# A change to a kernel

A Trainium2 kernel in raw Bass for eight cores. Each change is traced through the code before it is run; then its result is given, and at the end why.

## The inputs

From the reference program:

~~~python
kernel_name = 'mk_flamingo_gated_d1_seqx_r8_214b67'
~~~

The reference program's inputs, by name, type and shape, before any split over the cores:

~~~text
x: float32 [32, 64, 256]
ctx_2048: float32 [32, 64, 256]
g_xattn: float32 [1]
g_ffn: float32 [1]
L0_xattn_Wq: float32 [512, 64]
L0_xattn_Wkv: float32 [1024, 64]
L0_xattn_Wout: float32 [64, 512]
L0_xattn_bout: float32 [64]
L0_ffn_gate_w: float32 [8, 256]
L0_ffn_w1: float32 [8, 128, 256]
L0_ffn_w2: float32 [8, 256, 128]
L0_ffn_w3: float32 [8, 128, 256]
L0_ffn_ws1: float32 [128, 256]
L0_ffn_ws2: float32 [256, 128]
L0_ffn_ws3: float32 [128, 256]
~~~

## The kernel

This version passes the check below. Parts that the changes do not touch are left out, as marked.

~~~python
from contextlib import ExitStack
import numpy as np
import concourse.bass as bass
from concourse import mybir
F32 = mybir.dt.float32
F32R = mybir.dt.float32r
ALU = mybir.AluOpType
ACT = mybir.ActivationFunctionType
AX = mybir.AxisListType
CORES = 8
P = 128
B_ALL, C, N = 32, 64, 256
B = B_ALL // CORES
HEADS, DH = 8, 64
E_ROUTED, INTER = 8, 128
EXPERTS = E_ROUTED + 1
D = N
PAIRS = B // 2
TOK = B * C
JB = N // P
DB = D // P
EPS = 1e-5
LAG = 2
SECONDS_AFTER = {4: [0], 5: [1], 6: [2, 3], 7: [4], 8: [5, 6], 9: [7], 10: [8]}
SPLIT_AFTER = {4: [2], 5: [3, 4], 6: [5], 7: [6]}
ADDED_AFTER = {3: [0], 4: [1], 5: [2], 6: [3], 7: [4], 8: [5]}
LATE = EXPERTS - 2
EARLY = 4
BUSY = {"start": 18, "products": 3, "keys": 4, "tokens": 1}
G_BUFS = LAG + 1
SPLIT_IN = {1: [0], 2: [1], 3: [2], 4: [3], 5: [4, 5], 6: [6], 7: []}
LOW_IN = {1: [], 2: [0, 1], 3: [], 4: [2, 3], 5: [4, 5], 6: [], 7: [6]}
AT_ONCE = 1
W_COLS = 2 * DB * INTER + D
UC = C + 1
K_ID, K_EARLIER = 0, P
K_GATE = K_EARLIER + E_ROUTED ** 2
K_BO = K_GATE + 2
K_ROUTE = K_BO + 1
K_COLS = K_ROUTE + DB * E_ROUTED
HALF = HEADS // 2
HALVES, DUOS = 2 * B, 4 * B
LAST = B - 1
TURNS = range(1, HALVES)
STEP = C // 2
MAX_ROWS = C + STEP + 1
COLS = 64
GROUPS = [(0, 1, 2), (3, 4, 5), (6, 7)]
LAST_GROUPS = [(0, 1), (2, 3), (4,), (5,), (6,), (7,)]
NG = len(GROUPS)
LAST_BANKS = NG * LAST + len(LAST_GROUPS) - 2
RING_PAIRS = 3
def uses_in(n):
    scores, maxima, keys = -n % RING_PAIRS, (1 - n) % RING_PAIRS, (2 - n) % RING_PAIRS
    other = [("V", (n + 1) // 2, keys)] if n % 2 else [("Y", 0, keys)] if n == HALVES - 2 else []
    if n == 1:
        uses = [("S", 2 * n + 3, maxima), ("G", n + 2, keys), ("P", 2 * n + 1, scores), ("S", 2 * n + 4, maxima), *other, ("M", n + 1, scores)]
    elif n == HALVES - 1:
        uses = [("P", 2 * n, scores), ("X", 0, maxima), ("P", 2 * n + 1, scores)]
    else:
        uses = [("P", 2 * n, scores), ("G", n + 2, keys), ("S", 2 * n + 3, maxima), ("M", n + 1, maxima if n == HALVES - 2 else scores if other else keys)]
        uses += [*other, ("S", 2 * n + 4, maxima), ("P", 2 * n + 1, scores)]
    many = {"P": DUOS, "S": 2 * HALVES, "G": HALVES, "V": B, "M": HALVES, "Y": 1, "X": 1}
    return [((use, i), pair) for use, i, pair in uses if i < many[use] and (use, i) not in HEAD]
HEAD = {("G", 0): 0, ("S", 0): 1, ("S", 1): 2, ("G", 1): 0, ("P", 0): 1, ("M", 0): 2, ("S", 2): 0, ("P", 1): 1, ("S", 3): 2,
        ("G", 2): 0, ("M", 1): 1, ("S", 4): 1, ("P", 2): 2}
PAIRS_USED = [*HEAD.items()] + [use for n in TURNS for use in uses_in(n)]
RING, PAIR_OF = [[used[k] for used in PAIRS_USED] for k in range(2)]
RING_AT = {use: n for n, use in enumerate(RING)}
EARLIER = [max((m for m in range(n) if PAIR_OF[m] == PAIR_OF[n]), default=None) for n in range(len(RING))]
def groups_of(b):
    return GROUPS if b < LAST else LAST_GROUPS
def group_of(b, h):
    grp = [h in heads for heads in groups_of(b)].index(True)
    return groups_of(b)[grp], NG * b + grp
def normed(m):
    return m + 1 if m < NG * LAST else NG * LAST + LAST_GROUPS[m - NG * LAST][-1] + 1
def shape_constants():
    k = np.zeros((P, K_GATE), np.float32)
    k[:, K_ID:K_ID + P] = np.eye(P)
    k[:, K_EARLIER:K_GATE] = np.tri(E_ROUTED, k=-1).reshape(-1)
    return k
def need(eng, sem, value):
    if value > 0:
        eng.wait_ge(sem, value)
def build(nc, wqk, wvo, small, xc, xres, w_all, out):
    with ExitStack() as stack:
        def sb(name, shape, dt=F32):
            return stack.enter_context(nc.sbuf_tensor(name, shape, dt))
        def sem(name):
            return stack.enter_context(nc.semaphore(name))
        kst = sb("kst", [P, K_COLS])
        wqk_s = sb("wqk_s", [P, HEADS // 2, 2 * C])
        wvo_s = sb("wvo_s", [P, HEADS // 2, 2 * C])
        ident_r = sb("ident_r", [P, P], F32R)
# ... lines 96 to 99 left out
        nf = sb("nf", [P, HEADS, C])
        nh = sb("nh", [P, HEADS, C], F32R)
        nl = sb("nl", [P, HEADS, C], F32R)
        tg = sb("tg", [P, 2])
# ... lines 104 to 110 left out
        xc_s = sb("xc_s", [P, B, 2, N])
# ... lines 112 to 120 left out
        kh = [sb(f"kh{q}", [P, 2, N], F32R) for q in range(3)]
        kl = [sb(f"kl{q}", [P, 2, N], F32R) for q in range(3)]
        u = [sb(f"u{q}", [P, JB, HEADS, UC]) for q in range(2)]
        zeros = sb("zeros", [P, 1], F32R)
        nmax_first = sb("nmax_first", [P, JB, P], F32R)
        mx_first = sb("mx_first", [P, N], F32R)
        nmax = [sb(f"nmax{q}", [P, JB, P], F32R) for q in range(2)]
        mx = [sb(f"mx{q}", [P, N], F32R) for q in range(2)]
        ex = [sb(f"ex{q}", [P, 2, JB, N]) for q in range(4)]
# ... lines 130 to 132 left out
        xr = sb("xr", [P, PAIRS, D])
# ... lines 134 to 157 left out
        ring_banks = stack.enter_context(nc.psum_tensor("ring_banks", [P, RING_PAIRS, 2, 512], F32))
        pa_banks = stack.enter_context(nc.psum_tensor("pa_banks", [P, 2, 512], F32))
        pa = [pa_banks[:, t, :] for t in range(2)]
        phu = [ring_banks[:, 2, 0, :], ring_banks[:, 2, 1, :], ring_banks[:, 0, 1, :], ring_banks[:, 1, 1, :]]
        def gate_of(e):
            return phu[e % len(phu)][:, 0:TOK]
        def up_of(e):
            return phu[(e + (e == EXPERTS - 1)) % len(phu)][:, TOK:2 * TOK]
        def by_tokens(e):
            return phu[e].rearrange("p (t m i) -> p t m i", t=PAIRS, i=INTER)
        def by_pairs(t):
            return t.rearrange("p (t i) -> p t i", t=PAIRS)
        def gate_and_up(e):
            return [by_tokens(e)[:, :, m, :] for m in range(2)] if e < EARLY else [by_pairs(gate_of(e)), by_pairs(up_of(e))]
        py = [pa, [ring_banks[:, q, 0, :] for q in range(2)]]
        def result_of(e, t):
            return (phu[2 + t] if e == LATE else py[t][min(e, LATE) % 2])[:, 0:D]
        mprod = ring_banks[:, 2, :, 0:HEADS // 4 * C].rearrange("p i (k c) -> p i k c", c=C)
        nprod = pa_banks[:, :, 0:HEADS // 2 * C].rearrange("p o (k c) -> p o k c", c=C)
        wvo_in, small_in, x0_in, c0_in, xc1_in, xc_in, xr_in = (sem(f"{n}_in") for n in ("wvo", "small", "x0", "c0", "xc1", "xc", "xr"))
        wqk_in = [sem(f"wqk_in{i}") for i in range(2)]
        w_in = [sem(f"w_in{e}") for e in range(EXPERTS)]
        consts_done = sem("consts_done")
        zero_done = sem("zero_done")
        nothing_done = sem("nothing_done")
        mz_done = sem("mz_done")
# ... lines 184 to 188 left out
        ml_done = sem("ml_done")
        nprod_done = sem("nprod_done")
        nf_done = sem("nf_done")
        first_values = sem("first_values")
        nh_done = sem("nh_done")
        nl_done = sem("nl_done")
        sel_done = sem("sel_done")
# ... lines 196 to 204 left out
        ring_filled = sem("ring_filled")
        kh_done = sem("kh_done")
        kl_done = sem("kl_done")
        u_done = sem("u_done")
        max_done = sem("max_done")
        mi_done = sem("mi_done")
        first_maxima = sem("first_maxima")
        first_in = sem("first_in")
        exp_done = sem("exp_done")
        av_filled = sem("av_filled")
        rz_done = sem("rz_done")
# ... lines 216 to 220 left out
        res_done = sem("res_done")
# ... lines 222 to 227 left out
        xt_done = sem("xt_done")
# ... lines 229 to 255 left out
        out_done = sem("out_done")
        def rows_of(g):
            return slice(C * g, C * g + C)
        def ring_of(use, i):
            return ring_banks[:, PAIR_OF[RING_AT[use, i]], :, :]
        def filled(eng, use, i):
            eng.wait_ge(ring_filled, RING_AT[use, i] + 1)
        def turned_rows(t):
            return ring_banks[:, 0, 1, 0:D].rearrange("p (d i) -> p d i", i=P) if t < PAIRS - 1 else pa_banks[:, 0:DB, 0:P]
        def by_duos(t):
            return t[:, :, :].rearrange("r (i p g) c -> r p i (g c)", p=2, g=2)
        def by_halves(t):
            return t.rearrange("r p (i g) c -> r p i (g c)", g=2)
        def w1_of(w, m, db):
            return w[:, (m * DB + db) * INTER:(m * DB + db + 1) * INTER]
        def w13_of(w, db):
            return w[:, 0:2 * DB * INTER].rearrange("p (m d i) -> p d m i", m=2, i=INTER)[:, db, :, :]
        def split_of(e):
            return (glo_early, e + 1) if e < EARLY else (glo_done, e - EARLY + 1) if e < LATE else (glo_late, e - LATE + 1)
        def w2_of(w):
            return w[:, 2 * DB * INTER:]
        def sums_bank(m):
            return ring_banks[:, m - LAST_BANKS, 0, :] if m >= LAST_BANKS else pa[m % 2]
        def group_units(t, heads):
            return t[:, 0:len(heads) * JB * UC].rearrange("p (k c) -> p k c", c=UC)
        def sums_of(t):
            return pa[1][:, N:2 * N] if t == PAIRS - 1 else ring_of("Y", t)[:, 0, 0:N]
        def logits_of(t):
            return ring_banks[:, 1, 0, E_ROUTED * t:E_ROUTED * (t + 1)]
        first_rows = ring_banks[0:MAX_ROWS, 0, :, N:N + JB * C]
        ZEROS = 3 + 2
        SEL = 1 + 4
        block = stack.enter_context(nc.Block())
        @block.sync
        def _(sp):
            for i in range(2):
                sp.dma_start(wqk_s[:, 2 * i:2 * i + 2, :], wqk[:, 2 * i:2 * i + 2, :]).then_inc(wqk_in[i], 16)
            sp.wait_ge(c0_in, 16)
            sp.dma_start(wvo_s[:, :, :], wvo).then_inc(wvo_in, 16)
            sp.dma_start(kst[:, :], small).then_inc(small_in, 16)
            sp.dma_start(xc_s[:, 1, :, :], xc[:, 1, :, :]).then_inc(xc1_in, 16)
            sp.dma_start(xc_s[:, 2:B, :, :], xc[:, 2:B, :, :]).then_inc(xc_in, 16)
            sp.wait_ge(xc_in, 16)
            for e in range(EXPERTS):
                if e == 2:
                    sp.dma_start(xr[:, :, :], xres).then_inc(xr_in, 16)
                if e >= AT_ONCE:
                    sp.wait_ge(w_in[e - AT_ONCE], 16)
                sp.dma_start(w_raw[e][:, :], w_all[e, :, :]).then_inc(w_in[e], 16)
            for t in range(PAIRS):
                sp.wait_ge(y2_done[t], EXPERTS)
                sp.dma_start(out[:, t, :], x1[:, t, :]).then_inc(out_done, 16)
            sp.wait_ge(out_done, 16 * PAIRS)
        @block.tensor
        def _(pe):
            def keep_busy(times, banks):
                for _ in range(times):
                    pe.matmul(banks[0:1, 0, 0:N], zeros[:, :], zeros[:, :].broadcast_to([P, N]), start=True, stop=True)
# ... lines 314 to 320 left out
            def value_projections():
                pe.wait_ge(wvo_in, 16)
                for k in range(HEADS // 2):
                    for to in range(2):
                        for odd in range(2):
                            rows = rows_of(odd)
                            mm = pe.matmul(nprod[rows_of(to), odd, k, :], wvo_s[rows, k, 0:C], wvo_s[rows, k, C:2 * C], start=True, stop=True)
                mm.then_inc(nprod_done, 1)
            order = iter(RING)
            def ring(use, i):
                if (use, i) not in RING_AT:
                    return
                assert next(order) == (use, i)
                turn = RING_AT[use, i]
                if EARLIER[turn] is not None:
                    last, j = RING[EARLIER[turn]]
                    pe.wait_ge(*{"P": (exp_done, j + 1), "S": (max_done, j + 1), "G": (kl_done, j + 1), "V": (u_done, j + 1),
                                 "M": (mi_done, j + 1), "Y": (res_done, j + 1), "X": (xt_done, j + 1)}[last])
                product = {"P": duo_scores, "S": hi_scores, "G": keys, "V": values, "M": max_rows, "Y": turn_sums, "X": turn_tokens}[use]
                product(ring_of(use, i), i).then_inc(ring_filled, 1)
            def keys(banks, m):
                b, i = divmod(m, 2)
                if m == 0:
                    keep_busy(BUSY["products"], banks)
                if b == 0:
                    pe.wait_ge(mf_done, i + 1)
                    pe.wait_ge(c0_in, 16)
                    for p in range(2):
                        rows = rows_of(p)
                        heads = mf[rows, 2 * i:2 * i + 2, :].rearrange("r k c -> r (k c)")
                        mm = pe.matmul(banks[:, p, 0:N], heads, xc_s[rows, 0, 1, :], start=True, stop=True)
                    return mm
                pe.wait_ge(ml_done, 1)
                pe.wait_ge(ch_done, b)
                for step, (w, moving) in enumerate(((mh, ch), (ml, ch), (mh, cl))):
                    if step == 2:
                        pe.wait_ge(cl_done, b)
                    for p in range(2):
                        rows = rows_of(p)
                        heads = w[rows, 2 * i:2 * i + 2, :].rearrange("r k c -> r (k c)")
                        mm = pe.matmul(banks[:, p, 0:N], heads, moving[b][rows, :], start=(step == 0), stop=(step == 2))
                return mm
            def values(banks, b):
                pe.wait_ge(nh_done, 1)
                pe.wait_ge(cl_done, b)
                for step, (rows_t, w) in enumerate(((ch, nh), (cl, nh), (ch, nl))):
                    if step == 2:
                        pe.wait_ge(nl_done, 1)
                    for jb in range(JB):
                        rows = rows_of(jb)
                        mm = pe.matmul(banks[:, jb, :], rows_t[b][rows, P * jb:P * jb + P], w[rows, :, :].rearrange("r h c -> r (h c)"),
                                       start=(step == 0), stop=(step == 2))
                return mm
            def values_at_once():
                pe.wait_ge(nf_done, 1)
                for jb in range(JB):
                    rows = rows_of(jb)
                    mm = pe.matmul(pa[jb], xc_s[rows, 0, 1, P * jb:P * jb + P], nf[rows, :, :].rearrange("r h c -> r (h c)"), start=True, stop=True)
                mm.then_inc(first_values, 1)
            def hi_scores(banks, s):
                m, p = divmod(s, 2)
                b = m // 2
                if s == 0:
                    keep_busy(BUSY["keys"], banks)
                pe.wait_ge(kh_done, m + 1)
                pe.wait_ge(xh_done, b + 1)
                if s == 1:
                    pe.wait_ge(mf_done, 2)
                for ib in range(JB):
                    for g in range(2):
                        rows = rows_of(g)
                        mm = pe.matmul(banks[:, g, N * ib:N * ib + N], xh[b][rows, P * ib:P * ib + P], kh[m % 3][rows, p, :],
                                       start=(ib == 0), stop=(ib == JB - 1))
                return mm
            def turned_maxima(out, of):
                for ib in range(JB):
                    for s in range(2):
                        rows = rows_of(s)
                        mm = pe.matmul(out[:, s, C * ib:C * ib + C], of[rows, ib, 0:MAX_ROWS], ident_r[rows, C * s:C * s + C], start=True, stop=True)
                return mm
            def max_rows(banks, m):
                pe.wait_ge(max_done, 2 * (m + 1))
                return turned_maxima(banks[0:MAX_ROWS, :, 0:JB * C], nmax[m % 2])
            def first_max_rows():
                pe.wait_ge(max_done, 1)
                pe.wait_ge(kh_done, 2)
                pe.wait_ge(consts_done, 1)
                pe.wait_ge(zero_done, ZEROS)
                turned_maxima(first_rows, nmax_first).then_inc(first_maxima, 1)
            def duo_products(banks, d):
                m, p = divmod(d, 2)
                b = m // 2
                pe.wait_ge(kl_done, m + 1)
                pe.wait_ge(xl_done, b + 1)
                for step, (w, moving) in enumerate(((kh, xh), (kl, xh), (kh, xl))):
                    for jb in range(JB):
                        for g in range(2):
                            rows = rows_of(g)
                            pe.matmul(banks[:, g, N * jb:N * jb + N], w[m % 3][rows, p, P * jb:P * jb + P], moving[b][rows, :],
                                      start=(step == 0 and jb == 0), stop=False)
            def duo_scores(banks, d):
                m, p = divmod(d, 2)
                if d not in (0, 2):
                    duo_products(banks, d)
                if d == 0:
                    pe.wait_ge(sel_done, SEL)
                    pe.wait_ge(first_in, 1)
                else:
                    pe.wait_ge(mi_done, m + 1)
                rows_in = mx_first if d == 0 else mx[m % 2]
                for g in range(2):
                    rows = rows_of(g)
                    mm = pe.matmul(banks[:, g, :].rearrange("j (b i) -> j b i", i=N), sel[rows, p, :],
                                   rows_in[rows, :].unsqueeze(1).broadcast_to([C, JB, N]), start=False, stop=True)
                return mm
            def weighted(d):
                if not 0 <= d < DUOS:
                    return
                b, k = divmod(d, 4)
                pe.wait_ge(exp_done, d + 1)
                if k == 0:
                    pe.wait_ge(u_done, b + 1)
                for g in range(2):
                    h = 2 * k + g
                    heads, m = group_of(b, h)
                    if h == heads[0] and 2 <= m < LAST_BANKS:
                        pe.wait_ge(norm_done, normed(m - 2))
                    units = group_units(sums_bank(m), heads)
                    for ib in range(JB):
                        for jb in range(JB):
                            for q in range(0, P, COLS):
                                mm = pe.matmul(units[q:q + COLS, JB * heads.index(h) + ib, :], ex[d % 4][:, g, jb, P * ib + q:P * ib + q + COLS], u[b % 2][:, jb, h, :],
                                               start=(jb == 0), stop=(jb == JB - 1))
                    mm.then_inc(av_filled, 1)
            def turn_sums(banks, t):
                for p in range(2):
                    pe.wait_ge(acc_done[p], t + 1)
                for ib in range(JB):
                    mm = pe.transpose(sums_of(t)[:, P * ib:P * ib + P], acc[t][:, ib, :, :].rearrange("p b c -> p (b c)"), kst[:, K_ID:K_ID + P])
                return mm
            def residual_tokens(t):
                pe.wait_ge(xr_done, 1)
                pe.wait_ge(norm_done, normed(LAST_BANKS - 2))
                pe.matmul(sums_of(t), kst[:, K_ID:K_ID + P], xr[:, t, :], start=True, stop=False)
# ... lines 465 to 478 left out
            def route(t):
                pe.wait_ge(xt_done, t + 1)
                for db in range(DB):
                    gate_t = kst[:, K_ROUTE + E_ROUTED * db:K_ROUTE + E_ROUTED * (db + 1)]
                    mm = pe.matmul(logits_of(t), xt[:, db, P * t:P * t + P], gate_t, start=(db == 0), stop=(db == DB - 1))
                return mm
# ... lines 485 to 497 left out
            def turn_hidden(e):
                pe.wait_ge(g_done, e + 1)
                for t in range(PAIRS):
                    mm = pe.transpose(phu[e][:, P * t:P * t + P], g[e % G_BUFS][:, P * t:P * t + P], kst[:, K_ID:K_ID + P])
                mm.then_inc(hidden_turned, 1)
# ... lines 503 to 523 left out
            ring("S", 1)
            ring("G", 1)
            value_projections()
            first_max_rows()
            pe.wait_ge(max_done, 1)
            duo_products(ring_of("P", 0), 0)
            ring("P", 0)
            values_at_once()
            ring("M", 0)
            ring("S", 2)
            ring("P", 1)
            ring("S", 3)
            ring("G", 2)
            weighted(0)
            ring("M", 1)
            pe.wait_ge(max_done, 4)
            duo_products(ring_of("P", 2), 2)
            ring("S", 4)
            ring("P", 2)
            for n in TURNS:
                if n > 1:
                    ring("P", 2 * n)
                if n == 1:
                    ring("S", 2 * n + 3)
                    weighted(1)
                    ring("G", n + 2)
                    ring("P", 2 * n + 1)
                    ring("S", 2 * n + 4)
# ... lines 552 to 606 left out
        def _(act):
            def context_high(b):
                act.wait_ge(*((xc1_in, 16) if b == 1 else (xc_in, 16)))
                act.activation(ch[b][:, :], xc_s[:, b, 1, :], ACT.Copy).then_inc(ch_done, 1)
            def key_weights(i):
                act.wait_ge(mprod_done, i + 1)
                act.activation(mf[:, 2 * i:2 * i + 2, :], mprod[:, i, :, :], ACT.Copy).then_inc(mf_done, 1)
            def value_weights():
                act.wait_ge(nprod_done, 1)
                act.activation(by_duos(nf), by_halves(nprod), ACT.Copy).then_inc(nf_done, 1)
            def keys_high(m):
                if not 0 <= m < HALVES:
                    return
                filled(act, "G", m)
                act.activation(kh[m % 3][:, :, :], ring_of("G", m)[:, :, 0:N], ACT.Copy).then_inc(kh_done, 1)
            def max_in(m):
                if not 0 <= m < HALVES:
                    return
                filled(act, "M", m)
                if m < 2:
                    act.wait_ge(mz_done, m + 2)
                act.activation(mx[m % 2][0:MAX_ROWS, :].rearrange("r (b s i) -> r b s i", s=2, i=C),
                               ring_of("M", m)[0:MAX_ROWS, :, 0:JB * C].rearrange("r s (b i) -> r b s i", i=C), ACT.Copy).then_inc(mi_done, 1)
            def first_max_in():
                act.wait_ge(first_maxima, 1)
                act.wait_ge(mz_done, 1)
                act.activation(mx_first[0:MAX_ROWS, :].rearrange("r (b s i) -> r b s i", s=2, i=C),
                               first_rows.rearrange("r s (b i) -> r b s i", i=C), ACT.Copy).then_inc(first_in, 1)
            def expo(d):
                if not 0 <= d < DUOS:
                    return
                filled(act, "P", d)
                need(act, av_filled, 2 * (d - 4) + 2)
                act.activation(ex[d % 4][:, :, :, :].rearrange("j g b i -> j g (b i)"), ring_of("P", d), ACT.Exp).then_inc(exp_done, 1)
            def values_out(b):
                if b >= B:
                    return
                if b == 0:
                    act.wait_ge(first_values, 1)
                else:
                    filled(act, "V", b)
                need(act, av_filled, HEADS * (b - 1))
                act.wait_ge(tanh_done, 1)
                act.activation(u[b % 2][:, :, :, 0:C], (pa_banks[:, :, :] if b == 0 else ring_of("V", b)).rearrange("p b (h c) -> p b h c", c=C), ACT.Copy, scale=tg[:, 0:1]).then_inc(u_done, 1)
            def weights_high(e):
                act.wait_ge(w_in[e], 16)
                act.activation(w_hi[e][:, :], w_raw[e][:, :], ACT.Copy).then_inc(wh_done, 1)
            def turned_high(t):
                if t < PAIRS - 1:
# ... lines 656 to 661 left out
            def turned(t):
                act.wait_ge(xtl_done, DB * (t + 1))
                act.activation(xt[:, :, P * t:P * t + P], turned_rows(t), ACT.Copy).then_inc(xt_done, 1)
            act.dma_start(xc_s[:, 0, 0, :], xc[:, 0, 0, :]).then_inc(x0_in, 16)
            act.dma_start(xc_s[:, 0, 1, :], xc[:, 0, 1, :]).then_inc(c0_in, 16)
            key_weights(0)
            key_weights(1)
            keys_high(0)
            act.wait_ge(mf_done, 2)
            act.activation(mh[:, :, :], mf[:, :, :], ACT.Copy).then_inc(mh_done, 1)
            keys_high(1)
            value_weights()
            first_max_in()
            act.wait_ge(small_in, 16)
            act.activation(tg[:, :], kst[:, K_GATE:K_GATE + 2], ACT.Tanh).then_inc(tanh_done, 1)
            expo(0)
            max_in(0)
            context_high(1)
            values_out(0)
            expo(1)
            keys_high(2)
            max_in(1)
            act.wait_ge(nf_done, 1)
            act.activation(nh[:, :, :], nf[:, :, :], ACT.Copy).then_inc(nh_done, 1)
            for n in TURNS:
                expo(2 * n)
# ... lines 688 to 711 left out
            def tanh_half(e):
                act.wait_ge(*((hu_filled, e + 1) if e < EXPERTS - 1 else (gate_filled, 1)))
                need(act, hs_done, e - 1)
                act.activation(by_pairs(th[e % 2][:, :]), gate_and_up(e)[0], ACT.Tanh, scale=0.5).then_inc(th_done, 1)
            def hidden_high(e):
                act.wait_ge(*((hidden_turned, e + 1) if e < EARLY else (g_done, e + 1)))
                need(act, y2_filled[1], e - G_BUFS + 1)
                act.activation(gh[e % G_BUFS][:, :], phu[e][:, 0:TOK] if e < EARLY else g[e % G_BUFS][:, :], ACT.Copy).then_inc(ghi_done, 1)
            def result_out(e):
                act.wait_ge(y2_filled[1], e + 1)
                act.wait_ge(comb_done, 1)
                need(act, y2_done[1], e - 1)
                act.activation(ys[e % 2][:, :], result_of(e, 1), ACT.Copy, scale=comb[:, 1, e:e + 1]).then_inc(ys_done, 1)
# ... lines 725 to 742 left out
            result_out(LATE)
        @block.vector
        def _(dve):
            for t in (nmax_first, *nmax):
                dve.memset(t[:, :, :].bitcast(F32), 0.0).then_inc(zero_done, 1)
            for q in range(2):
                dve.memset(u[q][:, :, :, C:UC], 1.0).then_inc(zero_done, 1)
            def stats(b):
                dve.wait_ge(*((x0_in, 16) if b == 0 else (xc1_in, 16) if b == 1 else (xc_in, 16)))
                dve.bn_stats(bn6[:, b, :], xc_s[:, b, 0, :]).then_inc(bn_done, 1)
            def aggregate(b):
                dve.wait_ge(bn_done, b + 1)
                dve.bn_aggr(mv[:, b, :], bn6[:, b, :]).then_inc(stats_done, 1)
            def norm_high(b):
                dve.wait_ge(rstd_done, min(b + 1, 3))
                dve.tensor_scalar(xh[b][:, :], xc_s[:, b, 0, :], mv[:, b, 0:1], rstd[:, b:b + 1], ALU.subtract, ALU.mult).then_inc(xh_done, 1)
            def norm_full(b):
                dve.tensor_scalar(xn[b][:, :], xc_s[:, b, 0, :], mv[:, b, 0:1], rstd[:, b:b + 1], ALU.subtract, ALU.mult).then_inc(xn_done, 1)
            def keys_low(m):
                if not 0 <= m < HALVES:
                    return
                if m == 1:
                    dve.wait_ge(first_in, 1)
                dve.wait_ge(kh_done, m + 1)
                dve.tensor_tensor(kl[m % 3][:, :, :], ring_of("G", m)[:, :, 0:N], kh[m % 3][:, :, :].bitcast(F32), ALU.subtract).then_inc(kl_done, 1)
            def maxima(s):
                if not 0 <= s < 2 * HALVES:
                    return
                m, p = divmod(s, 2)
                filled(dve, "S", s)
                to = nmax_first if s == 0 else nmax[m % 2]
                columns = to[:, :, :].rearrange("i b (g p c) -> i g b p c", p=2, c=STEP)[:, :, :, p, 0]
                dve.tensor_reduce(columns, ring_of("S", s).rearrange("i g (b j) -> i g b j", j=N), AX.X, ALU.max, negate=True).then_inc(max_done, 1)
            def denominators(b, grp):
                heads, m = groups_of(b)[grp], NG * b + grp
                dve.wait_ge(av_filled, HEADS * b + heads[-1] + 1)
                at = JB * heads[0]
                dve.reciprocal(rz[:, b, at:at + JB * len(heads)], group_units(sums_bank(m), heads)[:, :, C]).then_inc(rz_done, 1)
# ... lines 781 to 813 left out
            def residual(t):
                filled(dve, "Y", t)
                dve.wait_ge(xr_done, 1)
                dve.tensor_tensor(x1[:, t, :], sums_of(t), xr[:, t, :], ALU.add).then_inc(res_done, 1)
# ... lines 818 to 840 left out
            def logits_out():
                dve.wait_ge(ring_filled, len(RING) + 3)
                dve.tensor_copy(logit[:, :, :].rearrange("p t e -> p (t e)"), ring_banks[:, 1, 0, 0:PAIRS * E_ROUTED]).then_inc(lg_done, 1)
# ... lines 844 to 898 left out
            def hidden_gate(e):
                dve.wait_ge(th_done, e + 1)
                dve.scalar_tensor_tensor(out=by_pairs(hs[e % 2][:, :]), in0=by_pairs(th[e % 2][:, :]), scalar=1.0, in1=gate_and_up(e)[0],
                                         op0=ALU.add, op1=ALU.mult).then_inc(hs_done, 1)
# ... lines 903 to 909 left out
            def hidden_low_early(e):
                dve.wait_ge(ghi_done, e + 1)
                dve.tensor_tensor(gl[e % G_BUFS][:, :], phu[e][:, 0:TOK], gh[e % G_BUFS][:, :].bitcast(F32), ALU.subtract).then_inc(glo_early, 1)
            def add_expert(e, t):
                dve.wait_ge(y2_filled[t], e + 1)
                need(dve, y2_done[t], e)
                dve.scalar_tensor_tensor(out=x1[:, t, :], in0=result_of(e, t), scalar=comb[:, t, e:e + 1], in1=x1[:, t, :],
                                         op0=ALU.mult, op1=ALU.add).then_inc(y2_done[t], 1)
            def over_experts(t):
                return t[:, :].unsqueeze(2).broadcast_to([P, PAIRS, E_ROUTED])
            def hidden_low_late(e):
                dve.wait_ge(ghi_done, e + 1)
                dve.tensor_tensor(gl[e % G_BUFS][:, :], g[e % G_BUFS][:, :], gh[e % G_BUFS][:, :].bitcast(F32), ALU.subtract).then_inc(glo_late, 1)
# ... lines 923 to 974 left out
        def _(pool):
            pool.memset(zeros[:, :].bitcast(F32), 0.0).then_inc(nothing_done, 1)
            pool.memset(minus_half[:, :], -0.5).then_inc(ve_done, 1)
            pool.memset(eps[:, :], EPS).then_inc(ve_done, 1)
            for t in (mx_first, *mx):
                pool.memset(t[:, :].bitcast(F32), 0.0).then_inc(mz_done, 1)
            pool.memset(sel[:, :, :].bitcast(F32), 0.0).then_inc(sel_done, 1)
            pool.wait_ge(sel_done, 1)
            for r in range(4):
                pool.memset(sel[STEP * r:STEP * r + 1, r % 2, :].bitcast(F32), 1.0).then_inc(sel_done, 1)
            pool.wait_ge(sel_done, SEL)
            pool.wait_ge(ve_done, 2)
            def rstd_of(bs, at):
                pool.wait_ge(stats_done, bs.stop)
                pool.tensor_tensor(ve[:, bs], mv[:, bs, 1], eps[:, bs], ALU.add).then_inc(ve_done, 1)
                pool.wait_ge(ve_done, at + 2)
                pool.tensor_tensor(rstd[:, bs], ve[:, bs], minus_half[:, bs], ALU.pow).then_inc(rstd_done, 1)
            def context_low(b):
                pool.wait_ge(ch_done, b)
                pool.tensor_tensor(cl[b][:, :], xc_s[:, b, 1, :], ch[b][:, :].bitcast(F32), ALU.subtract).then_inc(cl_done, 1)
            def x_low(b):
                pool.wait_ge(xn_done, b + 1)
                pool.wait_ge(xh_done, b + 1)
                pool.tensor_tensor(xl[b][:, :], xn[b][:, :], xh[b][:, :].bitcast(F32), ALU.subtract).then_inc(xl_done, 1)
            def weights_low(e):
                pool.wait_ge(wh_done, e + 1)
                pool.tensor_tensor(w_lo[e][:, :], w_raw[e][:, :], w_hi[e][:, :].bitcast(F32), ALU.subtract).then_inc(wl_done, 1)
# ... lines 1002 to 1013 left out
            def residual_x():
                pool.wait_ge(xr_in, 16)
                pool.wait_ge(tg_done, 1)
                pool.tensor_tensor(xr[:, :, :].rearrange("p t d -> p (t d)"), xr[:, :, :].rearrange("p t d -> p (t d)"),
                                   tgb[:, :].broadcast_to([P, PAIRS * D]), ALU.add).then_inc(xr_done, 1)
            def token_rstd(t):
                pool.wait_ge(statt_done, t + 1)
                pool.tensor_tensor(vet[:, t:t + 1], mvt[:, t, 1:2], eps[:, 0:1], ALU.add).then_inc(vet_done, 1)
                pool.wait_ge(vet_done, t + 1)
                pool.tensor_tensor(rstdt[:, t:t + 1], vet[:, t:t + 1], minus_half[:, 0:1], ALU.pow).then_inc(rstdt_done, 1)
            rstd_of(slice(0, 1), 1)
            x_low(0)
            pool.wait_ge(small_in, 16)
            pool.tensor_scalar(ident_r[:, :], kst[:, K_ID:K_ID + P], 1.0, None, ALU.mult).then_inc(consts_done, 1)
            pool.wait_ge(mh_done, 1)
            pool.tensor_tensor(ml[:, :, :], mf[:, :, :], mh[:, :, :].bitcast(F32), ALU.subtract).then_inc(ml_done, 1)
            context_low(1)
            rstd_of(slice(1, 2), 2)
# ... lines 1032 to 1061 left out
            def hidden_low(e):
                pool.wait_ge(ghi_done, e + 1)
                need(pool, y2_filled[1], e - G_BUFS + 1)
                pool.tensor_tensor(gl[e % G_BUFS][:, :], g[e % G_BUFS][:, :], gh[e % G_BUFS][:, :].bitcast(F32), ALU.subtract).then_inc(glo_done, 1)
            def add_result(e):
                pool.wait_ge(ys_done, e + 1)
                need(pool, y2_done[1], e)
                pool.tensor_tensor(x1[:, 1, :], x1[:, 1, :], ys[e % 2][:, :], ALU.add).then_inc(y2_done[1], 1)
# ... lines 1070 to 1075 left out
def kernel(**inputs):
    from concourse import bacc
    from concourse.bass_utils import run_bass_kernel_spmd
    def get(name):
        return np.ascontiguousarray(inputs[name])
    def by_pairs(w):
        return w.reshape(HEADS // 2, P, C).transpose(1, 0, 2)
# ... lines 1083 to 1091 left out
    shared = {
        "wqk": np.concatenate([wk, by_pairs(wq)], axis=2), "wvo": np.concatenate([wv, wo_t], axis=2),
        "small": np.concatenate([shape_constants(), np.tile(gates, (P, 1)), np.concatenate([bout, bout])[:, None], gate_t], axis=1),
# ... lines 1095 to 1097 left out
    def of_core(core):
        xs, cs = (t[B * core:B * core + B].transpose(1, 0, 2) for t in (x, ctx))
        rows = np.stack([xs, cs], axis=2)
        tokens = x[B * core:B * core + B].reshape(PAIRS, P, N).transpose(1, 0, 2)
        own = {"xc": np.concatenate([rows, rows]), "xres": tokens}
        return {f"in_{k}": np.ascontiguousarray(a) for k, a in (shared | own).items()}
# ... lines 1104 to 1106 left out
    args = [nc.dram_tensor(f"in_{k}", arrays[0][f"in_{k}"].shape, F32, kind="ExternalInput").ap() for k in names]
    out = nc.dram_tensor("out", (P, PAIRS, N), F32, kind="ExternalOutput").ap()
# ... lines 1109 to 1112 left out
~~~

## The check

Each version is built for the chip and then run in the instruction-level simulator with its race detector on. The run must end, and the outputs must be finite and agree with the reference within bounds. A version can fail by a data race, a semaphore race, a deadlock, NaN or inf, wrong values, a read of memory that it has not written, or a refusal by the build. The simulator fills memory that was never written with NaN and refuses most reads of bytes that still belong to an earlier tile.

## Change 1, to the kernel above

~~~diff
--- before.py
+++ after.py
@@ -50,6 +50,8 @@
 NG = len(GROUPS)
 LAST_BANKS = NG * LAST + len(LAST_GROUPS) - 2
 RING_PAIRS = 3
+PA_PAIR = RING_PAIRS
+DIRECT = 2
 def uses_in(n):
     scores, maxima, keys = -n % RING_PAIRS, (1 - n) % RING_PAIRS, (2 - n) % RING_PAIRS
     other = [("V", (n + 1) // 2, keys)] if n % 2 else [("Y", 0, keys)] if n == HALVES - 2 else []
@@ -62,8 +64,8 @@
         uses += [*other, ("S", 2 * n + 4, maxima), ("P", 2 * n + 1, scores)]
     many = {"P": DUOS, "S": 2 * HALVES, "G": HALVES, "V": B, "M": HALVES, "Y": 1, "X": 1}
     return [((use, i), pair) for use, i, pair in uses if i < many[use] and (use, i) not in HEAD]
-HEAD = {("G", 0): 0, ("S", 0): 1, ("S", 1): 2, ("G", 1): 0, ("P", 0): 1, ("M", 0): 2, ("S", 2): 0, ("P", 1): 1, ("S", 3): 2,
-        ("G", 2): 0, ("M", 1): 1, ("S", 4): 1, ("P", 2): 2}
+HEAD = {("G", 0): 1, ("S", 0): 0, ("S", 1): 2, ("G", 1): PA_PAIR, ("P", 0): 1, ("S", 2): 2, ("P", 1): 0, ("S", 3): PA_PAIR, ("V", 0): 1,
+        ("G", 2): 0, ("P", 2): 2, ("S", 4): 1}
 PAIRS_USED = [*HEAD.items()] + [use for n in TURNS for use in uses_in(n)]
 RING, PAIR_OF = [[used[k] for used in PAIRS_USED] for k in range(2)]
 RING_AT = {use: n for n, use in enumerate(RING)}
@@ -122,8 +124,7 @@
         kl = [sb(f"kl{q}", [P, 2, N], F32R) for q in range(3)]
         u = [sb(f"u{q}", [P, JB, HEADS, UC]) for q in range(2)]
         zeros = sb("zeros", [P, 1], F32R)
-        nmax_first = sb("nmax_first", [P, JB, P], F32R)
-        mx_first = sb("mx_first", [P, N], F32R)
+        nmax_direct = [sb(f"nmax_direct{m}", [P, 2, 2, JB], F32R) for m in range(DIRECT)]
         nmax = [sb(f"nmax{q}", [P, JB, P], F32R) for q in range(2)]
         mx = [sb(f"mx{q}", [P, N], F32R) for q in range(2)]
         ex = [sb(f"ex{q}", [P, 2, JB, N]) for q in range(4)]
@@ -174,7 +175,7 @@
             return (phu[2 + t] if e == LATE else py[t][min(e, LATE) % 2])[:, 0:D]
         mprod = ring_banks[:, 2, :, 0:HEADS // 4 * C].rearrange("p i (k c) -> p i k c", c=C)
         nprod = pa_banks[:, :, 0:HEADS // 2 * C].rearrange("p o (k c) -> p o k c", c=C)
-        wvo_in, small_in, x0_in, c0_in, xc1_in, xc_in, xr_in = (sem(f"{n}_in") for n in ("wvo", "small", "x0", "c0", "xc1", "xc", "xr"))
+        wvo_in, ident_in, small_in, x0_in, c0_in, xc1_in, xc_in, xr_in = (sem(f"{n}_in") for n in ("wvo", "ident", "small", "x0", "c0", "xc1", "xc", "xr"))
         wqk_in = [sem(f"wqk_in{i}") for i in range(2)]
         w_in = [sem(f"w_in{e}") for e in range(EXPERTS)]
         consts_done = sem("consts_done")
@@ -189,7 +190,6 @@
         ml_done = sem("ml_done")
         nprod_done = sem("nprod_done")
         nf_done = sem("nf_done")
-        first_values = sem("first_values")
         nh_done = sem("nh_done")
         nl_done = sem("nl_done")
         sel_done = sem("sel_done")
@@ -208,8 +208,6 @@
         u_done = sem("u_done")
         max_done = sem("max_done")
         mi_done = sem("mi_done")
-        first_maxima = sem("first_maxima")
-        first_in = sem("first_in")
         exp_done = sem("exp_done")
         av_filled = sem("av_filled")
         rz_done = sem("rz_done")
@@ -257,7 +255,10 @@
         def rows_of(g):
             return slice(C * g, C * g + C)
         def ring_of(use, i):
-            return ring_banks[:, PAIR_OF[RING_AT[use, i]], :, :]
+            pair = PAIR_OF[RING_AT[use, i]]
+            return pa_banks[:, :, :] if pair == PA_PAIR else ring_banks[:, pair, :, :]
+        def keys_of(m):
+            return ring_of("G", m)[:, :, N:2 * N] if PAIR_OF[RING_AT["G", m]] == PA_PAIR else ring_of("G", m)[:, :, 0:N]
         def filled(eng, use, i):
             eng.wait_ge(ring_filled, RING_AT[use, i] + 1)
         def turned_rows(t):
@@ -282,8 +283,7 @@
             return pa[1][:, N:2 * N] if t == PAIRS - 1 else ring_of("Y", t)[:, 0, 0:N]
         def logits_of(t):
             return ring_banks[:, 1, 0, E_ROUTED * t:E_ROUTED * (t + 1)]
-        first_rows = ring_banks[0:MAX_ROWS, 0, :, N:N + JB * C]
-        ZEROS = 3 + 2
+        ZEROS = 2 + 2
         SEL = 1 + 4
         block = stack.enter_context(nc.Block())
         @block.sync
@@ -292,7 +292,7 @@
                 sp.dma_start(wqk_s[:, 2 * i:2 * i + 2, :], wqk[:, 2 * i:2 * i + 2, :]).then_inc(wqk_in[i], 16)
             sp.wait_ge(c0_in, 16)
             sp.dma_start(wvo_s[:, :, :], wvo).then_inc(wvo_in, 16)
-            sp.dma_start(kst[:, :], small).then_inc(small_in, 16)
+            sp.dma_start(kst[:, P:K_COLS], small[:, P:K_COLS]).then_inc(small_in, 16)
             sp.dma_start(xc_s[:, 1, :, :], xc[:, 1, :, :]).then_inc(xc1_in, 16)
             sp.dma_start(xc_s[:, 2:B, :, :], xc[:, 2:B, :, :]).then_inc(xc_in, 16)
             sp.wait_ge(xc_in, 16)
@@ -335,7 +335,7 @@
                 if EARLIER[turn] is not None:
                     last, j = RING[EARLIER[turn]]
                     pe.wait_ge(*{"P": (exp_done, j + 1), "S": (max_done, j + 1), "G": (kl_done, j + 1), "V": (u_done, j + 1),
-                                 "M": (mi_done, j + 1), "Y": (res_done, j + 1), "X": (xt_done, j + 1)}[last])
+                                 "M": (mi_done, j - DIRECT + 1), "Y": (res_done, j + 1), "X": (xt_done, j + 1)}[last])
                 product = {"P": duo_scores, "S": hi_scores, "G": keys, "V": values, "M": max_rows, "Y": turn_sums, "X": turn_tokens}[use]
                 product(ring_of(use, i), i).then_inc(ring_filled, 1)
             def keys(banks, m):
@@ -348,7 +348,7 @@
                     for p in range(2):
                         rows = rows_of(p)
                         heads = mf[rows, 2 * i:2 * i + 2, :].rearrange("r k c -> r (k c)")
-                        mm = pe.matmul(banks[:, p, 0:N], heads, xc_s[rows, 0, 1, :], start=True, stop=True)
+                        mm = pe.matmul(keys_of(m)[:, p, :], heads, xc_s[rows, 0, 1, :], start=True, stop=True)
                     return mm
                 pe.wait_ge(ml_done, 1)
                 pe.wait_ge(ch_done, b)
@@ -361,6 +361,12 @@
                         mm = pe.matmul(banks[:, p, 0:N], heads, moving[b][rows, :], start=(step == 0), stop=(step == 2))
                 return mm
             def values(banks, b):
+                if b == 0:
+                    pe.wait_ge(nf_done, 1)
+                    for jb in range(JB):
+                        rows = rows_of(jb)
+                        mm = pe.matmul(banks[:, jb, :], xc_s[rows, 0, 1, P * jb:P * jb + P], nf[rows, :, :].rearrange("r h c -> r (h c)"), start=True, stop=True)
+                    return mm
                 pe.wait_ge(nh_done, 1)
                 pe.wait_ge(cl_done, b)
                 for step, (rows_t, w) in enumerate(((ch, nh), (cl, nh), (ch, nl))):
@@ -371,12 +377,6 @@
                         mm = pe.matmul(banks[:, jb, :], rows_t[b][rows, P * jb:P * jb + P], w[rows, :, :].rearrange("r h c -> r (h c)"),
                                        start=(step == 0), stop=(step == 2))
                 return mm
-            def values_at_once():
-                pe.wait_ge(nf_done, 1)
-                for jb in range(JB):
-                    rows = rows_of(jb)
-                    mm = pe.matmul(pa[jb], xc_s[rows, 0, 1, P * jb:P * jb + P], nf[rows, :, :].rearrange("r h c -> r (h c)"), start=True, stop=True)
-                mm.then_inc(first_values, 1)
             def hi_scores(banks, s):
                 m, p = divmod(s, 2)
                 b = m // 2
@@ -392,21 +392,26 @@
                         mm = pe.matmul(banks[:, g, N * ib:N * ib + N], xh[b][rows, P * ib:P * ib + P], kh[m % 3][rows, p, :],
                                        start=(ib == 0), stop=(ib == JB - 1))
                 return mm
-            def turned_maxima(out, of):
+            def max_rows(banks, m):
+                pe.wait_ge(max_done, 2 * (m + 1))
+                if m == DIRECT:
+                    pe.wait_ge(zero_done, ZEROS)
                 for ib in range(JB):
                     for s in range(2):
                         rows = rows_of(s)
-                        mm = pe.matmul(out[:, s, C * ib:C * ib + C], of[rows, ib, 0:MAX_ROWS], ident_r[rows, C * s:C * s + C], start=True, stop=True)
+                        mm = pe.matmul(banks[0:MAX_ROWS, s, C * ib:C * ib + C], nmax[m % 2][rows, ib, 0:MAX_ROWS], ident_r[rows, C * s:C * s + C], start=True, stop=True)
                 return mm
-            def max_rows(banks, m):
-                pe.wait_ge(max_done, 2 * (m + 1))
-                return turned_maxima(banks[0:MAX_ROWS, :, 0:JB * C], nmax[m % 2])
-            def first_max_rows():
-                pe.wait_ge(max_done, 1)
-                pe.wait_ge(kh_done, 2)
-                pe.wait_ge(consts_done, 1)
-                pe.wait_ge(zero_done, ZEROS)
-                turned_maxima(first_rows, nmax_first).then_inc(first_maxima, 1)
+            def direct_maxima(banks, d):
+                m, p = divmod(d, 2)
+                if d == 0:
+                    pe.wait_ge(consts_done, 1)
+                pe.wait_ge(max_done, d + 1)
+                for g in range(2):
+                    for ib in range(JB):
+                        mm = pe.matmul(banks[:, g, :].rearrange("j (b i) -> j b i", i=N)[:, :, P * ib:P * ib + P],
+                                       nmax_direct[m][:, p, g, ib:ib + 1].broadcast_to([P, P]), ident_r[:, :].unsqueeze(1).broadcast_to([P, JB, P]),
+                                       start=False, stop=(ib == JB - 1))
+                return mm
             def duo_products(banks, d):
                 m, p = divmod(d, 2)
                 b = m // 2
@@ -420,18 +425,16 @@
                                       start=(step == 0 and jb == 0), stop=False)
             def duo_scores(banks, d):
                 m, p = divmod(d, 2)
-                if d not in (0, 2):
-                    duo_products(banks, d)
-                if d == 0:
+                duo_products(banks, d)
+                if m < DIRECT:
+                    return direct_maxima(banks, d)
+                if m == DIRECT:
                     pe.wait_ge(sel_done, SEL)
-                    pe.wait_ge(first_in, 1)
-                else:
-                    pe.wait_ge(mi_done, m + 1)
-                rows_in = mx_first if d == 0 else mx[m % 2]
+                pe.wait_ge(mi_done, m - DIRECT + 1)
                 for g in range(2):
                     rows = rows_of(g)
                     mm = pe.matmul(banks[:, g, :].rearrange("j (b i) -> j b i", i=N), sel[rows, p, :],
-                                   rows_in[rows, :].unsqueeze(1).broadcast_to([C, JB, N]), start=False, stop=True)
+                                   mx[m % 2][rows, :].unsqueeze(1).broadcast_to([C, JB, N]), start=False, stop=True)
                 return mm
             def weighted(d):
                 if not 0 <= d < DUOS:
@@ -440,6 +443,9 @@
                 pe.wait_ge(exp_done, d + 1)
                 if k == 0:
                     pe.wait_ge(u_done, b + 1)
+                if d == 0:
+                    filled_before = max(i for use, i in HEAD if use == "S" and HEAD[use, i] == PA_PAIR)
+                    pe.wait_ge(max_done, filled_before + 1)
                 for g in range(2):
                     h = 2 * k + g
                     heads, m = group_of(b, h)
@@ -524,22 +530,15 @@
             ring("S", 1)
             ring("G", 1)
             value_projections()
-            first_max_rows()
-            pe.wait_ge(max_done, 1)
-            duo_products(ring_of("P", 0), 0)
             ring("P", 0)
-            values_at_once()
-            ring("M", 0)
             ring("S", 2)
             ring("P", 1)
             ring("S", 3)
+            ring("V", 0)
             ring("G", 2)
+            ring("P", 2)
             weighted(0)
-            ring("M", 1)
-            pe.wait_ge(max_done, 4)
-            duo_products(ring_of("P", 2), 2)
             ring("S", 4)
-            ring("P", 2)
             for n in TURNS:
                 if n > 1:
                     ring("P", 2 * n)
@@ -618,20 +617,15 @@
                 if not 0 <= m < HALVES:
                     return
                 filled(act, "G", m)
-                act.activation(kh[m % 3][:, :, :], ring_of("G", m)[:, :, 0:N], ACT.Copy).then_inc(kh_done, 1)
+                act.activation(kh[m % 3][:, :, :], keys_of(m), ACT.Copy).then_inc(kh_done, 1)
             def max_in(m):
-                if not 0 <= m < HALVES:
+                if not DIRECT <= m < HALVES:
                     return
                 filled(act, "M", m)
-                if m < 2:
-                    act.wait_ge(mz_done, m + 2)
+                if m < DIRECT + 2:
+                    act.wait_ge(mz_done, 2)
                 act.activation(mx[m % 2][0:MAX_ROWS, :].rearrange("r (b s i) -> r b s i", s=2, i=C),
                                ring_of("M", m)[0:MAX_ROWS, :, 0:JB * C].rearrange("r s (b i) -> r b s i", i=C), ACT.Copy).then_inc(mi_done, 1)
-            def first_max_in():
-                act.wait_ge(first_maxima, 1)
-                act.wait_ge(mz_done, 1)
-                act.activation(mx_first[0:MAX_ROWS, :].rearrange("r (b s i) -> r b s i", s=2, i=C),
-                               first_rows.rearrange("r s (b i) -> r b s i", i=C), ACT.Copy).then_inc(first_in, 1)
             def expo(d):
                 if not 0 <= d < DUOS:
                     return
@@ -641,13 +635,10 @@
             def values_out(b):
                 if b >= B:
                     return
-                if b == 0:
-                    act.wait_ge(first_values, 1)
-                else:
-                    filled(act, "V", b)
+                filled(act, "V", b)
                 need(act, av_filled, HEADS * (b - 1))
                 act.wait_ge(tanh_done, 1)
-                act.activation(u[b % 2][:, :, :, 0:C], (pa_banks[:, :, :] if b == 0 else ring_of("V", b)).rearrange("p b (h c) -> p b h c", c=C), ACT.Copy, scale=tg[:, 0:1]).then_inc(u_done, 1)
+                act.activation(u[b % 2][:, :, :, 0:C], ring_of("V", b).rearrange("p b (h c) -> p b h c", c=C), ACT.Copy, scale=tg[:, 0:1]).then_inc(u_done, 1)
             def weights_high(e):
                 act.wait_ge(w_in[e], 16)
                 act.activation(w_hi[e][:, :], w_raw[e][:, :], ACT.Copy).then_inc(wh_done, 1)
@@ -664,6 +655,8 @@
                 act.activation(xt[:, :, P * t:P * t + P], turned_rows(t), ACT.Copy).then_inc(xt_done, 1)
             act.dma_start(xc_s[:, 0, 0, :], xc[:, 0, 0, :]).then_inc(x0_in, 16)
             act.dma_start(xc_s[:, 0, 1, :], xc[:, 0, 1, :]).then_inc(c0_in, 16)
+            act.wait_ge(x0_in, 16)
+            act.dma_start(kst[:, 0:P], small[:, 0:P]).then_inc(ident_in, 16)
             key_weights(0)
             key_weights(1)
             keys_high(0)
@@ -671,16 +664,13 @@
             act.activation(mh[:, :, :], mf[:, :, :], ACT.Copy).then_inc(mh_done, 1)
             keys_high(1)
             value_weights()
-            first_max_in()
             act.wait_ge(small_in, 16)
             act.activation(tg[:, :], kst[:, K_GATE:K_GATE + 2], ACT.Tanh).then_inc(tanh_done, 1)
             expo(0)
-            max_in(0)
             context_high(1)
+            expo(1)
             values_out(0)
-            expo(1)
             keys_high(2)
-            max_in(1)
             act.wait_ge(nf_done, 1)
             act.activation(nh[:, :, :], nf[:, :, :], ACT.Copy).then_inc(nh_done, 1)
             for n in TURNS:
@@ -743,7 +733,7 @@
             result_out(LATE)
         @block.vector
         def _(dve):
-            for t in (nmax_first, *nmax):
+            for t in nmax:
                 dve.memset(t[:, :, :].bitcast(F32), 0.0).then_inc(zero_done, 1)
             for q in range(2):
                 dve.memset(u[q][:, :, :, C:UC], 1.0).then_inc(zero_done, 1)
@@ -762,16 +752,16 @@
                 if not 0 <= m < HALVES:
                     return
                 if m == 1:
-                    dve.wait_ge(first_in, 1)
+                    dve.wait_ge(nf_done, 1)
                 dve.wait_ge(kh_done, m + 1)
-                dve.tensor_tensor(kl[m % 3][:, :, :], ring_of("G", m)[:, :, 0:N], kh[m % 3][:, :, :].bitcast(F32), ALU.subtract).then_inc(kl_done, 1)
+                dve.tensor_tensor(kl[m % 3][:, :, :], keys_of(m), kh[m % 3][:, :, :].bitcast(F32), ALU.subtract).then_inc(kl_done, 1)
             def maxima(s):
                 if not 0 <= s < 2 * HALVES:
                     return
                 m, p = divmod(s, 2)
                 filled(dve, "S", s)
-                to = nmax_first if s == 0 else nmax[m % 2]
-                columns = to[:, :, :].rearrange("i b (g p c) -> i g b p c", p=2, c=STEP)[:, :, :, p, 0]
+                columns = (nmax_direct[m][:, p, :, :] if m < DIRECT else
+                           nmax[m % 2][:, :, :].rearrange("i b (g p c) -> i g b p c", p=2, c=STEP)[:, :, :, p, 0])
                 dve.tensor_reduce(columns, ring_of("S", s).rearrange("i g (b j) -> i g b j", j=N), AX.X, ALU.max, negate=True).then_inc(max_done, 1)
             def denominators(b, grp):
                 heads, m = groups_of(b)[grp], NG * b + grp
@@ -976,7 +966,7 @@
             pool.memset(zeros[:, :].bitcast(F32), 0.0).then_inc(nothing_done, 1)
             pool.memset(minus_half[:, :], -0.5).then_inc(ve_done, 1)
             pool.memset(eps[:, :], EPS).then_inc(ve_done, 1)
-            for t in (mx_first, *mx):
+            for t in mx:
                 pool.memset(t[:, :].bitcast(F32), 0.0).then_inc(mz_done, 1)
             pool.memset(sel[:, :, :].bitcast(F32), 0.0).then_inc(sel_done, 1)
             pool.wait_ge(sel_done, 1)
@@ -1023,7 +1013,7 @@
                 pool.tensor_tensor(rstdt[:, t:t + 1], vet[:, t:t + 1], minus_half[:, 0:1], ALU.pow).then_inc(rstdt_done, 1)
             rstd_of(slice(0, 1), 1)
             x_low(0)
-            pool.wait_ge(small_in, 16)
+            pool.wait_ge(ident_in, 16)
             pool.tensor_scalar(ident_r[:, :], kst[:, K_ID:K_ID + P], 1.0, None, ALU.mult).then_inc(consts_done, 1)
             pool.wait_ge(mh_done, 1)
             pool.tensor_tensor(ml[:, :, :], mf[:, :, :], mh[:, :, :].bitcast(F32), ALU.subtract).then_inc(ml_done, 1)
~~~

### Trace

1. The diff, in order.
- `PA_PAIR = 3`, `DIRECT = 2`. HEAD is reordered: G0:1, S0:0, S1:2, G1:pa, P0:1, S2:2, P1:0, S3:pa, V0:1, G2:0, P2:2, S4:1. M0 and M1 are gone.
- `nmax_first` and `mx_first` go; `nmax_direct[2]` of [P,2,2,JB] comes.
- `ident_in` is added; `first_values`, `first_maxima` and `first_in` go.
- `ring_of` can return `pa_banks`; `keys_of` takes columns 256:512 there. ZEROS is 4.
- The `small` DMA is split: columns from P on by SP, the identity by ACT.
- The M entry waits `mi_done` at j-DIRECT+1. `keys`, `values`, `max_rows`, `direct_maxima`, `duo_scores`, `weighted` and the PE head change.
- ACT: `keys_high`, `max_in`, `values_out`, the new DMA, the order of the head.
- DVE: memsets, `keys_low(1)` on `nf_done`, `maxima`. Pool: memsets, `ident_in`.

2. Do the ring reuses get the right waits? P0 on pair 1 follows G0, `kl_done` 1. S2 on pair 2 follows S1, `max_done` 2. P1 on pair 0 follows S0, `max_done` 1. S3 on pa follows G1, `kl_done` 2. V0 follows P0, `exp_done` 1. G2 follows P1, `exp_done` 2. P2 follows S2, `max_done` 3. S4 follows V0, `u_done` 1. For n=1, S5 on pair 0 follows G2 (`kl_done` 3), G3 on pair 1 follows S4 (`max_done` 5), and P3 on pair 2 follows P2 (`exp_done` 3). The first M is M2, and a use after it waits `mi_done` 1; M7 gives 6. The counts fit.

3. Can the head deadlock? ACT runs G0, G1, value weights, expo(0), expo(1), values_out(0), keys_high(2). PE fills P0, S2, P1, S3, V0, G2 in a matching order. `keys_low(1)` waits `nf_done`, which needs only wvo and the projections that PE issues directly after G1. `weighted(0)` waits for `u_done` 1 and `max_done` 4, both from uses already issued. DVE's call order is in left-out lines, but each printed dependence points backwards.

4. Is `direct_maxima` right? S scores put i on partitions, and the reduce gives [i, g, ib], stored in `nmax_direct[m][:, p, :, :]`. The stationary operand is one column broadcast to [P, P], the moving one is the identity over [P, JB, P]. The output [128, 2, 128] is then -max of row i, on every partition j, at columns N*b + P*ib + i. That matches P's layout `N * jb` plus i. With `start=False` it adds, since `duo_products` began each bank with `start` at jb 0 and wrote all 512 columns. N is 256 columns per matmul, in one bank. For d=0..3 the wait is `max_done` d+1, so each slice has been written. Values are sound; the zero-step stationary pattern stays on dim 1 and dim 0 steps by row.

5. Removed wait: `first_max_rows` had PE wait on `zero_done`, and `weighted(0)` reads the ones column `u[0][..., C]`. PE now waits on `zero_done` only at M2, later. Are the memsets ordered before it? They sit first on DVE's queue, which the Trainium skill's PSUM page calls strict FIFO, and PE has waited `max_done` 4 from a much later DVE instruction. DVE's own `wait_ge(bn_done, b + 1)` also comes after the memsets in that queue. The ones are there.

6. The identity and the rest of `kst`: Pool waits `ident_in` 16 for `kst[:, 0:P]`, then `consts_done`, which PE waits for at d=0, so later transposes by PE are covered. `K_ROUTE` is read by PE after `xt_done` from ACT, which had waited `small_in`. Other readers, in left-out lines, cannot be checked. The two DMAs write disjoint columns.

7. `mx`: two Pool memsets and `mz_done` 2 before M2 and M3, so rows beyond MAX_ROWS are zero. `mi_done` m-1 in `duo_scores` is 1 for m=2. `sel_done` is waited at m=2. `nmax[0]` for M2 has zeros and `max_done` 6. All present.

8. The pa banks now hold G1 at columns 256:512 and `nprod` at 0:256, in the same two banks. Bytes are disjoint; are the accesses kept apart by bank? The accesses are: PE writes G1 (both banks, p=0,1); ACT `keys_high(1)` reads `keys_of(1)` over both; PE `value_projections` writes `nprod[rows_of(to), odd, k, :]`, over both banks and all quadrants; ACT `value_weights` reads them; DVE `keys_low(1)` reads `keys_of(1)`.
 - DVE against PE and ACT: `dve.wait_ge(nf_done, 1)` puts the DVE read behind the nprod writes and reads. Ordered.
 - ACT's two reads are on one queue. Ordered.
 - PE's nprod writes against ACT's read in `keys_high(1)`: PE issues `ring("G", 1)` and then `value_projections()`, whose only wait is `pe.wait_ge(wvo_in, 16)`. wvo is issued by SP after `c0_in` and says nothing about ACT. ACT starts its read at `ring_filled` 4, exactly when PE goes on.

9. Could another line order that last pair? `kh_done` 2 is first waited by PE at S2 (m=1), after the projections. `mf_done` 2, waited by G1, precedes the read. The old code had G1 on ring pair 0 and nprod in pa, so its projections needed no wait; its `first_max_rows`, which did share G1's banks in disjoint columns, had `pe.wait_ge(kh_done, 2)`. That wait was removed. The PSUM page says a TensorE write and a ScalarE read on one bank and quadrant collide even at disjoint columns. The pair is open.

10. S3 on pa: `kl_done` 2 implies `nf_done`, so nprod has been read. `weighted(0)` on pa[0] waits `max_done` 4, so S3 has been read. Both are closed.

11. Weighing: ring, values, zeros and deadlock hold. The open place is PE's nprod write against ACT's `keys_high(1)` read in the pa banks. If wvo arrives late the overlap may not happen in time, but nothing orders it. The forecast is a PSUM bank conflict, met early in the head.

Verdict before the run: it fails with a data race (chance of passing: 37 in 100).

### Result

The version failed with a data race.

~~~text
PsumBankConflict: PSUM bank conflict (core 0): Activation READ(pa_banks) and the earlier PE WRITE(pa_banks) both use PSUM bank 6, partitions 0-31, and nothing orders them: the earlier instruction is PE instruction #54 and engine Activation is only synchronized with PE instructions through #45.
Prior Instruction I-151 :  PE Matmult out=[dt.float32@pa_banks_set+128:[[1024, 64], [1, 64]]] in=[dt.float32@wvo_s_set+320:[[512, 64], [1, 64]], dt.float32@wvo_s_set+256:[[512, 64], [1, 64]]] start_tensor_calc=True stop_tensor_calc=True tile_size=(64, 64) tile_position=(0, 0) 
Current Instruction I-1265 : ACT Activation wait:S[ring_filled]>=4 out=[dt.float32r@kh1_set:[[512, 128], [1, 512]]] in=[dt.float32@pa_banks_set+256:[[1024, 128], [512, 2], [1, 256]], 0, 1, 0] func=ActivationFunctionType.Copy  update:S[kh_done]++1
~~~

## Trying a fix

Steps 8 and 9 found this fault: PE #54 is an `nprod` write from `value_projections`, unordered against the read in `keys_high(1)`, which waits only `ring_filled` 4 and covers PE through #45. Both use bank 6. The projections must wait for `kh_done` 2.

~~~diff
--- before.py
+++ after.py
@@ -321,4 +321,5 @@
             def value_projections():
                 pe.wait_ge(wvo_in, 16)
+                pe.wait_ge(kh_done, 2)
                 for k in range(HEADS // 2):
                     for to in range(2):
~~~

`kh_done` 2 comes from `keys_high(1)` itself, so every `nprod` write follows that read. No cycle arises: ACT needs only G1 and `mf_done` 2 there, and runs `value_weights` afterwards. DVE's read already follows `nf_done`, and S3 follows `kl_done` 2. The remaining risk is a second fault in left-out lines, such as a reader of `kst` that relied on Pool's former wait on `small_in`; the printed counts all fit. Chance of passing: 82 in 100.

The patched version passed the check.

The run confirms that the added wait closes the reported conflict and that no second fault shows; it was not made on a chip. The patch cures the fault and gives up the overlap of the projections with ACT's queue up to the end of `keys_high(1)`, which includes the copy into `mh` before it. "The projections must wait for `kh_done` 2" is too strong: by the printed waits, holding ACT's read until `nprod_done` 1 would also order the pair.

## Why change 1 failed

The deciding rule is on the Trainium skill's PSUM page: a TensorE write and a ScalarE read of one bank and quadrant at once collide even in disjoint columns. Before the change, separate banks protected this pair, since G1 lay on ring pair 0. A chip is exposed too: an actual overlap raises `PSUM_COLLISION` and mostly gives the reader wrong data. Whether the timings meet on a chip was not run.

The trace in hindsight. Steps 8 and 9 decided it, and both hold: step 8 found that the projections' "only wait is `pe.wait_ge(wvo_in, 16)`", and step 9 that PE first waits for `kh_done` 2 after them. The ring counts of step 2, the `mi_done` values of steps 2 and 7 and the pa columns of step 8 hold on recount.

The result settles the pair left open in step 9. The patched version leaves the direct maxima, the zeros and the reuse waits as they were and passes, which supports steps 2 to 7 for the check. Steps 3 and 6 left DVE's call order and some readers of `kst` to unprinted lines.

To carry over. When a ring use moves into PSUM banks that another product already fills in other columns, check every access of that use against every access of the other product by a different engine, by bank and quadrant. Reads against reads count too, and so do PE writes issued after the fill that the reader waits for.
